# A change to a kernel

A Trainium2 kernel in Tile. Each change is traced through the code before it is run; then its result is given, and at the end why.

## The reference

~~~python
import numpy as np
import jax
import jax.numpy as jnp
def _softmax(x, axis=-1):
    return jax.nn.softmax(x, axis=axis)
def _gelu(x):
    return jax.nn.gelu(x, approximate=True)
def _silu(x):
    return jax.nn.silu(x)
def _sigmoid(x):
    return jax.nn.sigmoid(x)
def _layernorm(x, axis=-1, eps=1e-05):
    m = jnp.mean(x, axis=axis, keepdims=True)
    v = jnp.var(x, axis=axis, keepdims=True)
    return (x - m) / jnp.sqrt(v + eps)
def _scatter_add(tgt, idx, src, axis=0):
    return tgt.at[idx].add(src)
def _segment_sum(src, seg, n):
    return jax.ops.segment_sum(src, seg, n)
kernel_name = 'mk_macaron_d1_jaxref_r8_c379bd'
def setup_inputs(seed: int=0):
    np.random.seed(seed)
    _w = jnp.asarray
    def _L0_attn_setup():
        import jax, jax.numpy as jnp
        import numpy as np
        import math
        DIM = 128
        NUM_HEADS = 16
        HEAD_DIM = DIM // NUM_HEADS
        MAX_BIAS = 8.0
        SCALE = HEAD_DIM ** (-0.5)
        def _alibi_slopes(n):
            def pow2(n):
                start = 2.0 ** (-2.0 ** (-(math.log2(n) - 3)))
                return [start * start ** i for i in range(n)]
            if math.log2(n).is_integer():
                return pow2(n)
            c = 2 ** math.floor(math.log2(n))
            return pow2(c) + _alibi_slopes(2 * c)[0::2][:n - c]
        def _rotate_half(t):
            t1, t2 = jnp.split(t, 2, axis=-1)
            return jnp.concatenate([-t2, t1], axis=-1)
        key = jax.random.key(seed)
        k1, k2, k3, k4 = jax.random.split(key, 4)
        B, N, C = (2, 256, DIM)
        x = jax.random.normal(k1, (B, N, C), dtype=jnp.float32)
        qkv_w = jax.random.normal(k2, (3 * C, C), dtype=jnp.float32) * C ** (-0.5)
        proj_w = jax.random.normal(k3, (C, C), dtype=jnp.float32) * C ** (-0.5)
        proj_b = jax.random.normal(k4, (C,), dtype=jnp.float32) * 0.01
        slopes = jnp.asarray(np.array(_alibi_slopes(NUM_HEADS), dtype=np.float32))
        return {'x': x, 'qkv_w': qkv_w, 'proj_w': proj_w, 'proj_b': proj_b, 'slopes': slopes}
    _L0_attn_in = _L0_attn_setup()
    def _L0_ffn_setup():
        import jax, jax.numpy as jnp
        import numpy as np
        D = 128
        F = 352
        E = 8
        TOP_K = 2
        key = jax.random.key(seed)
        ks = jax.random.split(key, 6)
        std = 0.02
        x = jax.random.normal(ks[0], (2, 256, D), dtype=jnp.float32)
        router_w = jax.random.normal(ks[1], (D, E), dtype=jnp.float32) * std
        w1 = jax.random.normal(ks[2], (E, D, F), dtype=jnp.float32) * std
        v1 = jax.random.normal(ks[3], (E, D, F), dtype=jnp.float32) * std
        w2 = jax.random.normal(ks[4], (E, F, D), dtype=jnp.float32) * std
        bias = jnp.zeros((D,), dtype=jnp.float32)
        return {'x': x, 'router_w': router_w, 'w1': w1, 'v1': v1, 'w2': w2, 'bias': bias}
    _L0_ffn_in = _L0_ffn_setup()
    _d = {'L0_attn_x': _L0_attn_in['x'], 'L0_attn_qkv_w': _L0_attn_in['qkv_w'], 'L0_attn_proj_w': _L0_attn_in['proj_w'], 'L0_attn_proj_b': _L0_attn_in['proj_b'], 'L0_attn_slopes': _L0_attn_in['slopes'], 'L0_ffn_router_w': _L0_ffn_in['router_w'], 'L0_ffn_w1': _L0_ffn_in['w1'], 'L0_ffn_v1': _L0_ffn_in['v1'], 'L0_ffn_w2': _L0_ffn_in['w2'], 'L0_ffn_bias': _L0_ffn_in['bias']}
    _x0 = _d['L0_attn_x']
    _d['L0_attn_x'] = jax.random.normal(jax.random.fold_in(jax.random.key(seed), 1), (8, 256, 128), dtype=_x0.dtype)
    del _x0
    return _d
def reference(L0_attn_x, L0_attn_qkv_w, L0_attn_proj_w, L0_attn_proj_b, L0_attn_slopes, L0_ffn_router_w, L0_ffn_w1, L0_ffn_v1, L0_ffn_w2, L0_ffn_bias):
    def _L0_attn_ref(x, qkv_w, proj_w, proj_b, slopes):
        import jax, jax.numpy as jnp
        import numpy as np
        import math
        DIM = 128
        NUM_HEADS = 16
        HEAD_DIM = DIM // NUM_HEADS
        MAX_BIAS = 8.0
        SCALE = HEAD_DIM ** (-0.5)
        def _alibi_slopes(n):
            def pow2(n):
                start = 2.0 ** (-2.0 ** (-(math.log2(n) - 3)))
                return [start * start ** i for i in range(n)]
            if math.log2(n).is_integer():
                return pow2(n)
            c = 2 ** math.floor(math.log2(n))
            return pow2(c) + _alibi_slopes(2 * c)[0::2][:n - c]
        def _rotate_half(t):
            t1, t2 = jnp.split(t, 2, axis=-1)
            return jnp.concatenate([-t2, t1], axis=-1)
        B, N, C = x.shape
        H, D = (NUM_HEADS, HEAD_DIM)
        qkv = (x @ qkv_w.T).reshape(B, N, 3, H, D).transpose(2, 0, 3, 1, 4)
        q, k, v = (qkv[0], qkv[1], qkv[2])
        inv_freq = 1.0 / 10000.0 ** (jnp.arange(0, D, 2, dtype=jnp.float32) / D)
        freqs = jnp.arange(N, dtype=jnp.float32)[:, None] * inv_freq[None, :]
        sin = jnp.tile(jnp.sin(freqs), (1, 2))
        cos = jnp.tile(jnp.cos(freqs), (1, 2))
        q = q * cos + _rotate_half(q) * sin
        k = k * cos + _rotate_half(k) * sin
        attn = jnp.einsum('bhqd,bhkd->bhqk', q, k) * SCALE
        pos = jnp.arange(N, dtype=jnp.float32)
        diff = pos[None, :] - pos[:, None]
        diff = jnp.where(diff > 0, 0.0, diff)
        alibi = diff[None, :, :] * slopes[:, None, None] * MAX_BIAS
        attn = attn + alibi[None]
        w = jax.nn.softmax(attn, axis=-1)
        out = jnp.einsum('bhqk,bhkd->bhqd', w, v)
        out = out.transpose(0, 2, 1, 3).reshape(B, N, C)
        return out @ proj_w.T + proj_b
    def _L0_ffn_ref(x, router_w, w1, v1, w2, bias):
        import jax, jax.numpy as jnp
        import numpy as np
        D = 128
        F = 352
        E = 8
        TOP_K = 2
        B, S, d = x.shape
        xt = x.reshape(B * S, d)
        scores = jax.nn.softmax(xt @ router_w, axis=-1)
        expert_weights, expert_idx = jax.lax.top_k(scores, TOP_K)
        h = jax.nn.gelu(jnp.einsum('td,edf->tef', xt, w1), approximate=False) * jnp.einsum('td,edf->tef', xt, v1)
        y = jnp.einsum('tef,efd->ted', h, w2)
        yk = jnp.take_along_axis(y, expert_idx[:, :, None], axis=1)
        out = jnp.sum(expert_weights[:, :, None] * yk, axis=1) + bias
        return out.reshape(B, S, d)
    x = L0_attn_x
    x = x + 0.5 * _L0_ffn_ref(_layernorm(x, axis=-1), L0_ffn_router_w, L0_ffn_w1, L0_ffn_v1, L0_ffn_w2, L0_ffn_bias)
    x = x + _L0_attn_ref(_layernorm(x, axis=-1), L0_attn_qkv_w, L0_attn_proj_w, L0_attn_proj_b, L0_attn_slopes)
    x = x + 0.5 * _L0_ffn_ref(_layernorm(x, axis=-1), L0_ffn_router_w, L0_ffn_w1, L0_ffn_v1, L0_ffn_w2, L0_ffn_bias)
    return x
_drawn_inputs = setup_inputs
def setup_inputs(seed=0):
    import zlib
    import numpy as np
    out = dict(_drawn_inputs(seed))
    spreads = {'L0_ffn_bias': (0.0, 0.1)}
    factors = {'L0_attn_proj_b': 5.756,
     'L0_ffn_router_w': 8.0,
     'L0_ffn_w1': 8.0,
     'L0_ffn_v1': 8.0,
     'L0_ffn_w2': 8.0}
    for name, (base, spread) in spreads.items():
        noise = np.random.default_rng([zlib.crc32(name.encode()), seed]).standard_normal(out[name].shape)
        drawn = base * np.exp(spread * noise) if base else spread * noise
        out[name] = jnp.asarray(drawn.astype(out[name].dtype))
    for name, factor in factors.items():
        out[name] = (out[name] * factor).astype(out[name].dtype)
    return out
~~~

## The kernel

This version passes the check below. Lines that stand in the diff are not repeated here, as marked.

~~~python
from contextlib import ExitStack
import concourse.bass as bass
import concourse.tile as tile
from concourse import mybir
from concourse.masks import make_identity
from concourse._compat import with_exitstack
F32 = mybir.dt.float32
I32 = mybir.dt.int32
AF = mybir.ActivationFunctionType
ALU = mybir.AluOpType
AX = mybir.AxisListType
P = 128
# ... lines 13 to 26 stand in the diff
    tc: tile.TileContext,
    x: bass.AP,
    qkv_wT: bass.AP,
    proj_wT: bass.AP,
    proj_b: bass.AP,
    slopes: bass.AP,
    router_w: bass.AP,
    w1: bass.AP,
    v1: bass.AP,
    w2: bass.AP,
    bias: bass.AP,
    rope: bass.AP,
    out: bass.AP,
):
    nc = tc.nc
    xf = x.rearrange("b (n p) d -> p (b n) d", p=P)
    of = out.rearrange("b (n p) d -> p (b n) d", p=P)
    const = ctx.enter_context(tc.tile_pool(name="const", bufs=1))
    res = ctx.enter_context(tc.tile_pool(name="res", bufs=1))
    work = ctx.enter_context(tc.tile_pool(name="work", bufs=2))
    PS = bass.MemoryType.PSUM
# ... lines 48 to 53 stand in the diff
        nc.sync.dma_start(t, xf[:, b * TT : (b + 1) * TT, :])
# ... lines 55 to 75 stand in the diff
    nc.sync.dma_start(pwT, proj_wT)
    cs = const.tile([P, 2, 2, 2, HD], F32, name="cs")
    nc.sync.dma_start(cs, rope.rearrange("(n p) a b d -> p n a b d", p=P))
    nc.sync.dma_start(pb, proj_b.partition_broadcast(P))
    nc.sync.dma_start(sl, slopes.partition_broadcast(P))
    ident = const.tile([P, P], F32, name="ident")
    make_identity(nc, ident)
    eps = const.tile([P, 1], F32, name="eps")
    nc.vector.memset(eps, LN_EPS)
    tri = const.tile([P, E, E], F32, name="tri")
    nc.gpsimd.memset(tri, 1.0)
    nc.gpsimd.affine_select(
# ... lines 88 to 93 stand in the diff
        nc.gpsimd.memset(t, 0.0)
        qkpad.append(t)
    vpad = []
    for i in range(3):
        t = const.tile([P, 2, H, 32], F32, tag=f"vp{i}", name=f"vp{i}")
# ... lines 99 to 114 stand in the diff
        for g in gens:
            for _ in g:
                pass
    def ln_stats(xt, tag):
        st = work.tile([P, TT, 6], F32, tag="st", name=f"st_{tag}")
        mv = work.tile([P, TT, 2], F32, tag="mv", name=f"mv_{tag}", bufs=4)
        for t in range(TT):
            nc.vector.bn_stats(st[:, t, :], xt[:, t, :])
            nc.vector.bn_aggr(mv[:, t, :], st[:, t, :])
        rs = work.tile([P, TT], F32, tag="rs", name=f"rs_{tag}", bufs=4)
        nc.scalar.activation(rs, mv[:, :, 1], AF.Sqrt, bias=eps)
        return mv, rs
    def ln_apply(xt, stats, xn, xnT, tag):
        mv, rs = stats
        nc.vector.reciprocal(rs, rs)
        for t in range(TT):
            nc.vector.tensor_scalar(
                xn[:, t, :], xt[:, t, :], mv[:, t, 0:1], rs[:, t : t + 1],
                ALU.subtract, ALU.mult,
            )
        yield
        pt = ps_b.tile([P, TB], F32, tag="B", name=f"lnT_{tag}")
        for t in range(TT):
            nc.tensor.transpose(pt[:, t * P : (t + 1) * P], xn[:, t, :], ident)
# ... lines 139 to 145 stand in the diff
        yield
        mx = work.tile([P, TT], F32, tag="r_mx", name=f"r_mx_{tag}")
        sc = work.tile([P, TT, E], F32, tag="r_sc", name=f"r_sc_{tag}")
        sm = work.tile([P, TT], F32, tag="r_sm", name=f"r_sm_{tag}")
        full = [P, TT, E]
        nc.vector.tensor_reduce(mx, pl, AX.X, ALU.max)
        nc.vector.tensor_tensor(sc, pl, mx.unsqueeze(2).to_broadcast(full), ALU.subtract)
        nc.scalar.activation(sc, sc, AF.Exp)
        yield
        nc.vector.tensor_reduce(sm, sc, AX.X, ALU.add)
        nc.vector.reciprocal(sm, sm)
        nc.vector.tensor_tensor(sc, sc, sm.unsqueeze(2).to_broadcast(full), ALU.mult)
        yield
        quad = [P, TT, E, E]
        other = sc.unsqueeze(2).to_broadcast(quad)
        own = sc.unsqueeze(3).to_broadcast(quad)
        gt = work.tile(quad, F32, tag="r_gt", name=f"r_gt_{tag}")
        eq = work.tile(quad, F32, tag="r_eq", name=f"r_eq_{tag}")
        nc.vector.tensor_tensor(gt, other, own, ALU.is_gt)
        nc.vector.tensor_tensor(eq, other, own, ALU.is_equal)
        nc.vector.tensor_tensor(eq, eq, tri.unsqueeze(1).to_broadcast(quad), ALU.mult)
        yield
# ... lines 168 to 275 stand in the diff
            x1b[b], x1, pb.unsqueeze(1).to_broadcast([P, TT, D]), ALU.add
# ... lines 277 to 283 stand in the diff
        blk, off = s // 2, (s % 2) * SEQ
        qT = work.tile([P, 4, SEQ], F32, tag="qT", name=f"qT_{s}")
        kT = work.tile([P, 4, SEQ], F32, tag="kT", name=f"kT_{s}")
        vs = vpad[s % 3]
        seqs[s] = (qT, kT, vs)
        pads = []
        for t in range(2):
            pq = ps_c.tile([P, 3 * D], F32, tag="C", name=f"qkv_{s}_{t}")
            nc.tensor.matmul(
                pq, an[blk][:, off + t * P : off + (t + 1) * P], qkvT, start=True, stop=True
            )
            yield
            nc.scalar.copy(
                vs[:, t, :, 0:HD], pq[:, 2 * D :].rearrange("p (h d) -> p h d", d=HD)
            )
            qk = pq[:, : 2 * D].rearrange("p (a h d) -> p a h d", a=2, d=HD)
            t1 = work.tile([P, 2, H, HD], F32, tag="t1", name=f"t1_{s}_{t}")
            t2 = work.tile([P, 2, H, HD], F32, tag="t2", name=f"t2_{s}_{t}")
            def tab(i, d0, d1):
                return cs[:, t, i, :, d0:d1].unsqueeze(2).to_broadcast([P, 2, H, d1 - d0])
            h2 = HD // 2
            nc.vector.tensor_tensor(t1, qk, tab(0, 0, HD), ALU.mult)
            nc.vector.tensor_tensor(t2[:, :, :, 0:h2], qk[:, :, :, h2:HD], tab(1, 0, h2), ALU.mult)
            nc.vector.tensor_tensor(t2[:, :, :, h2:HD], qk[:, :, :, 0:h2], tab(1, h2, HD), ALU.mult)
            pad = qkpad[t]
            nc.gpsimd.tensor_tensor(pad[:, :, :, 0:HD], t1, t2, ALU.add)
            pads.append(pad)
            yield
        for a, dst in ((0, qT), (1, kT)):
            for g2 in range(2):
                pt = ps_b.tile([P, 2, SEQ], F32, tag="B", name=f"qkT_{s}_{a}_{g2}")
                for gi in range(2):
                    g = g2 * 2 + gi
                    for t in range(2):
                        nc.tensor.transpose(
                            pt[:, gi, t * P : (t + 1) * P],
                            pads[t][:, a, g * 4 : (g + 1) * 4, :].rearrange("p h d -> p (h d)"),
                            ident,
                        )
                if g2 == 0:
                    nc.scalar.copy(dst[:, 0:2, :], pt)
                else:
                    nc.vector.tensor_copy(dst[:, 2:4, :], pt)
                yield
    def scores(s, g, st):
        qT, kT, _ = seqs[s]
        ps = [
            ps_a.tile([P, 2, SEQ], F32, tag="A", name=f"s_{s}_{g}_{j}") for j in range(4)
        ]
        for qb in range(2):
            for j in range(4):
                r = slice(32 * j, 32 * j + HD)
                nc.tensor.matmul(
                    ps[j][:, qb, :], qT[r, g, qb * P : (qb + 1) * P], kT[r, g, :],
                    start=True, stop=True,
                )
# ... lines 340 to 355 stand in the diff
        return es
    def turn(s, g, es):
        ets = []
        for j in range(4):
            pt = ps_b.tile([P, 2, SEQ], F32, tag="B", name=f"eT_{s}_{g}_{j}")
            for kc in range(2):
                for qb in range(2):
                    nc.tensor.transpose(
                        pt[:, kc, qb * P : (qb + 1) * P],
                        es[j][:, qb, kc * P : (kc + 1) * P], ident,
                    )
            et = work.tile([P, 2, SEQ], F32, tag="et", name=f"et_{s}_{g}_{j}", bufs=8)
            if j % 2:
                nc.scalar.copy(et, pt)
            else:
                nc.vector.tensor_copy(et, pt)
            ets.append(et)
        return ets
    def values(s, g, ets):
        _, _, vs = seqs[s]
        po = ps_c.tile([P, SEQ], F32, tag="C", name=f"o_{s}_{g}")
        for kc in range(2):
            for j in range(4):
                nc.tensor.matmul(
                    po[32 * j : 32 * (j + 1), :], vs[:, kc, 4 * g + j, :], ets[j][:, kc, :],
                    start=(kc == 0), stop=(kc == 1),
                )
        oT = work.tile([P, SEQ], F32, tag="og", name=f"og_{s}_{g}")
        nc.scalar.copy(oT, po)
        return oT
    def normalize(s, g, oT, st):
        if g == 0:
            st["o"] = work.tile([P, 2, D], F32, tag="o", name=f"os_{s}")
        pt = ps_b.tile([P, 2, 4, 32], F32, tag="B", name=f"ogT_{s}_{g}")
        for qb in range(2):
            nc.tensor.transpose(
                pt[:, qb, :, :].rearrange("p j d -> p (j d)"), oT[:, qb * P : (qb + 1) * P], ident
            )
        rs = work.tile([P, 2, 4], F32, tag="ars", name=f"ars_{s}_{g}")
        nc.vector.reciprocal(rs, pt[:, :, :, HD])
        w = 4 * HD
        nc.vector.tensor_tensor(
            st["o"][:, :, g * w : (g + 1) * w].rearrange("p q (j d) -> p q j d", d=HD),
            pt[:, :, :, 0:HD], rs.unsqueeze(3).to_broadcast([P, 2, 4, HD]), ALU.mult,
        )
    x2 = {}
    def att_post(s, st):
        blk, t0 = s // 2, (s % 2) * 2
        if t0 == 0:
            x2[blk] = res.tile([P, TT, D], F32, tag=f"x0_{blk}", name=f"x2_{blk}")
        o = st["o"]
        pt = ps_b.tile([P, SEQ], F32, tag="B", name=f"oT_{s}")
        for qb in range(2):
            nc.tensor.transpose(pt[:, qb * P : (qb + 1) * P], o[:, qb, :], ident)
        oT = work.tile([P, SEQ], F32, tag="oT", name=f"oTs_{s}")
        nc.scalar.copy(oT, pt)
        yield
        pp = ps_c.tile([P, 2, D], F32, tag="C", name=f"pr_{s}")
        for qb in range(2):
            nc.tensor.matmul(
                pp[:, qb, :], oT[:, qb * P : (qb + 1) * P], pwT, start=True, stop=True
            )
        nc.vector.tensor_tensor(
# ... lines 419 to 435 stand in the diff
                side.pop(0)
            if not side:
                return
    steps = [(s, g) for s in range(NB) for g in range(4)]
    st, turned, summed, es = {}, {}, {}, {}
    for n in range(len(steps) + 3):
        nxt = None
        if n < len(steps):
            s, g = steps[n]
# ... lines 445 to 450 stand in the diff
        if n - 3 in summed:
            s, g = steps[n - 3]
            normalize(s, g, summed.pop(n - 3), st[s])
            if g == 3:
                side.append(att_post(s, st[s]))
                if s % 2 == 1:
                    side.append(block_post(s // 2))
        if n - 2 in turned:
            s, g = steps[n - 2]
            summed[n - 2] = values(s, g, turned.pop(n - 2))
        if n - 1 in es:
            s, g = steps[n - 1]
            turned[n - 1] = turn(s, g, es.pop(n - 1))
        advance(4)
        if n < len(steps) and steps[n][1] == 3 and steps[n][0] + 1 < NB:
            run(prep)
# ... lines 467 to 477 stand in the diff
    fr = (np.arange(SEQ, dtype=np.float32)[:, None] * inv[None, :]).astype(np.float64)
    sin, cos = np.sin(fr), np.cos(fr)
    cos = np.concatenate([cos, cos], axis=1)
    sin = np.concatenate([-sin, sin], axis=1)
    scale = HD ** -0.5
    table = np.stack(
        [np.stack([cos * scale, cos], axis=1), np.stack([sin * scale, sin], axis=1)], axis=1
    )
    return np.ascontiguousarray(table.astype(np.float32))
def kernel(**inputs):
    import numpy as np
    import concourse.bacc as bacc
    from concourse.bass_utils import run_bass_kernel_spmd
    nc = bacc.Bacc("TRN2", target_bir_lowering=False, num_devices=1)
    given = {k: np.asarray(v) for k, v in inputs.items()}
    laid = {
        "x": given["L0_attn_x"],
        "qkv_wT": given["L0_attn_qkv_w"].T,
        "proj_wT": given["L0_attn_proj_w"].T,
        "proj_b": given["L0_attn_proj_b"],
        "slopes": given["L0_attn_slopes"],
        "router_w": given["L0_ffn_router_w"],
        "w1": given["L0_ffn_w1"],
        "v1": given["L0_ffn_v1"],
        "w2": given["L0_ffn_w2"],
        "bias": given["L0_ffn_bias"],
        "rope": _rope(),
    }
    arrays, args = {}, []
    for name, a in laid.items():
        a = np.ascontiguousarray(a)
        arrays[f"in_{name}_dram"] = a
        args.append(
            nc.dram_tensor(
                f"in_{name}_dram", a.shape, mybir.dt.from_np(a.dtype), kind="ExternalInput"
            ).ap()
        )
    args.append(nc.dram_tensor("out_0_dram", (NB, SEQ, D), F32, kind="ExternalOutput").ap())
    with tile.TileContext(nc) as tc:
        tile_macaron(tc, *args)
    r = run_bass_kernel_spmd(nc, [arrays], core_ids=[0])
    return r.results[0]["out_0_dram"]
~~~

## The check

Each version is built for the chip and then run in the instruction-level simulator with its race detector on. The run must end, and the outputs must be finite and agree with the reference within bounds. A version can fail by a data race, a semaphore race, a deadlock, NaN or inf, wrong values, a read of memory that it has not written, or a refusal by the build. The simulator fills memory that was never written with NaN and refuses most reads of bytes that still belong to an earlier tile. Tile gives a tile its slot at its first write; tiles of one tag take their slots in the order in which the code first writes them, while other ready work may be reordered; a deadlock over slots is found when the kernel is built. The race detector takes semaphore waits and drains, with what follows from them, as order. Queue order serves between TensorE's matmuls and transposes, except in the row-tile case below; on another engine it does not order a compute instruction's write after an earlier compute instruction's read, whatever the distance. It also counts as data races, when nothing orders them, two engines on one PSUM bank and 32-partition quadrant, reads included; two matmuls from different row tiles of one tiling mode into one bank and quadrant; and two Pool instructions in which different Q7 cores both read or both write the same 16 partitions, the cores being counted from each operand's start partition. A wait on an engine's compute instruction covers its earlier compute instructions. Most reads of SBUF or PSUM bytes last written under another tensor's name are refused, padding included.

## Change 1, to the kernel above

~~~diff
--- before.py
+++ after.py
@@ -13,14 +13,17 @@
 D = 128
 E = 8
 F = 352
-FC = [(0, 128), (128, 128), (256, 96)]
 NB, SEQ = 8, 256
 NBLK = 4
 TT = 4
 TB = TT * P
 H, HD = 16, 8
 LN_EPS = 1e-5
-LAG = 2
+C2 = 118
+WW = 2 * F + 3 * D
+REG = NB * SEQ
+NT = (2 * NB * SEQ + E * (P - 1)) // P
+ROWS = E * REG + NT * P
 @with_exitstack
 def tile_macaron(
     ctx: ExitStack,
@@ -48,6 +51,7 @@
     ps_a = ctx.enter_context(tc.tile_pool(name="ps_a", bufs=4, space=PS))
     ps_b = ctx.enter_context(tc.tile_pool(name="ps_b", bufs=2, space=PS))
     ps_c = ctx.enter_context(tc.tile_pool(name="ps_c", bufs=2, space=PS))
+    dram = ctx.enter_context(tc.tile_pool(name="dram", bufs=1, space=bass.MemoryType.DRAM))
     xs0 = []
     for b in range(NBLK):
         t = res.tile([P, TT, D], F32, tag=f"x0_{b}", name=f"x0_{b}")
@@ -55,21 +59,21 @@
         xs0.append(t)
     rw = const.tile([P, E], F32, name="rw")
     nc.scalar.dma_start(rw, router_w)
-    w1s = const.tile([P, E, F], F32, name="w1s")
-    v1s = const.tile([P, E, F], F32, name="v1s")
-    w2s = const.tile([P, E, len(FC), D], F32, name="w2s")
+    wall = const.tile([P, E, WW], F32, name="wall")
     hb = const.tile([P, D], F32, name="hb")
     pb = const.tile([P, D], F32, name="pb")
     sl = const.tile([P, H], F32, name="sl")
+    nc.gpsimd.memset(wall[:, :, 2 * F + 2 * D :], 0.0)
+    nc.scalar.dma_start(hb, bias.partition_broadcast(P))
     for e in range(E):
-        nc.sync.dma_start(w1s[:, e, :], w1[e])
-        nc.scalar.dma_start(v1s[:, e, :], v1[e])
-        nc.sync.dma_start(
-            w2s[:, e, 0:2, :], w2[e, 0:256, :].rearrange("(c p) d -> p c d", p=P)
-        )
-        nc.scalar.dma_start(w2s[:96, e, 2, :], w2[e, 256:F, :])
-        if e == 0:
-            nc.scalar.dma_start(hb, bias.partition_broadcast(P))
+        nc.sync.dma_start(wall[:, e, 0:F], w1[e])
+        nc.scalar.dma_start(wall[:, e, F : 2 * F], v1[e])
+    for e in range(E):
+        for c in range(3):
+            n = min(C2, F - C2 * c)
+            nc.sync.dma_start(
+                wall[:n, e, 2 * F + c * D : 2 * F + (c + 1) * D], w2[e, C2 * c : C2 * c + n, :]
+            )
     qkvT = const.tile([P, 3 * D], F32, name="qkvT")
     nc.sync.dma_start(qkvT, qkv_wT)
     pwT = const.tile([P, D], F32, name="pwT")
@@ -88,6 +92,34 @@
         out=tri, in_=tri, compare_op=ALU.is_gt, fill=0.0, base=0,
         pattern=[[1, E], [-1, E]], channel_multiplier=0,
     )
+    before = const.tile([P, P], F32, name="before")
+    nc.gpsimd.memset(before, 1.0)
+    nc.gpsimd.affine_select(
+        out=before, in_=before, compare_op=ALU.is_gt, fill=0.0, base=0,
+        pattern=[[1, P]], channel_multiplier=-1,
+    )
+    ones = const.tile([P, P], F32, name="ones")
+    nc.gpsimd.memset(ones, 1.0)
+    def counting(shape, pattern, name):
+        ci = const.tile(shape, I32, name=f"{name}_i")
+        nc.gpsimd.iota(ci, pattern=pattern, base=0, channel_multiplier=0)
+        cf = const.tile(shape, F32, name=name)
+        nc.vector.tensor_copy(cf, ci)
+        return cf
+    regions = counting([P, E], [[REG, E]], "regions")
+    steps128 = counting([P, E, 16], [[0, E], [P, 16]], "steps128")
+    tiles = counting([P, NT, E], [[1, NT], [0, E]], "tiles")
+    upto = const.tile([P, E, E], F32, name="upto")
+    nc.gpsimd.memset(upto, 1.0)
+    nc.gpsimd.affine_select(
+        out=upto, in_=upto, compare_op=ALU.is_ge, fill=0.0, base=0,
+        pattern=[[1, E], [-1, E]], channel_multiplier=0,
+    )
+    hs = []
+    for i in range(3):
+        t = const.tile([P, 3 * C2], F32, tag=f"h{i}", name=f"h{i}")
+        nc.gpsimd.memset(t[:, F:], 0.0)
+        hs.append(t)
     qkpad = []
     for i in range(2):
         t = const.tile([P, 2, H, 32], F32, tag=f"qkp{i}", name=f"qkp{i}")
@@ -99,16 +131,17 @@
         nc.gpsimd.memset(t, 0.0)
         nc.gpsimd.memset(t[:, :, :, HD : HD + 1], 1.0)
         vpad.append(t)
-    alibi = const.tile([P, H, 2, SEQ], F32, name="alibi")
+    strip = SEQ + P
+    alibi = const.tile([P, H, strip], F32, name="alibi")
     def build_alibi():
-        di = work.tile([P, 2, SEQ], I32, tag="di", name="di", bufs=1)
-        nc.gpsimd.iota(di, pattern=[[-P, 2], [1, SEQ]], base=0, channel_multiplier=-1)
-        df = work.tile([P, 2, SEQ], F32, tag="df", name="df", bufs=1)
+        di = work.tile([P, strip], I32, tag="di", name="di", bufs=1)
+        nc.gpsimd.iota(di, pattern=[[1, strip]], base=-P, channel_multiplier=-1)
+        df = work.tile([P, strip], F32, tag="df", name="df", bufs=1)
         nc.vector.tensor_copy(df, di)
         nc.vector.tensor_scalar(df, df, 0.0, None, ALU.min)
         for h in range(H):
             nc.gpsimd.tensor_scalar(
-                alibi[:, h, :, :], df, sl[:, h : h + 1], 8.0, ALU.mult, ALU.mult
+                alibi[:, h, :], df, sl[:, h : h + 1], 8.0, ALU.mult, ALU.mult
             )
             yield
     def run(*gens):
@@ -139,7 +172,14 @@
         yield
         nc.scalar.copy(xnT, pt)
         yield
-    def route(xnT, wt, tag):
+    class Part:
+        def __init__(self, i):
+            self.i = i
+            self.xs = dram.tile([ROWS, D], F32, tag=f"xs{i}", name=f"xs{i}")
+            self.ys = dram.tile([ROWS, D], F32, tag=f"ys{i}", name=f"ys{i}")
+            self.next = regions
+            self.table = None
+    def route(part, b, xn, xnT, io, tag):
         pl = ps_c.tile([P, TT, E], F32, tag="C", name=f"rl_{tag}")
         for t in range(TT):
             nc.tensor.matmul(pl[:, t, :], xnT[:, t * P : (t + 1) * P], rw, start=True, stop=True)
@@ -168,108 +208,180 @@
         nc.vector.tensor_tensor(gt, gt, eq, ALU.add)
         rank = work.tile(full, F32, tag="r_rank", name=f"r_rank_{tag}")
         nc.vector.tensor_reduce(rank, gt, AX.X, ALU.add)
-        nc.vector.scalar_tensor_tensor(wt, rank, 1.5, sc, ALU.is_lt, ALU.mult)
-        yield
+        both = work.tile(full, F32, tag="r_both", name=f"r_both_{tag}")
+        nc.vector.tensor_scalar(both, rank, 1.5, None, ALU.is_lt)
+        pick = work.tile([P, 2, TT, E], F32, tag="r_pick", name=f"r_pick_{tag}")
+        for k in range(2):
+            nc.vector.tensor_scalar(pick[:, k], rank, float(k), None, ALU.is_equal)
+        yield
+        pp = ps_c.tile([P, 2, TT, E], F32, tag="C", name=f"rp_{tag}")
+        nc.tensor.matmul(pp[:, 0], before, both, start=True, stop=True)
+        nc.tensor.matmul(pp[:, 1], ones, both, start=True, stop=True)
+        upon = work.tile([P, TT + 1, E], F32, tag="r_upon", name=f"r_upon_{tag}", bufs=3)
+        for t in range(TT):
+            nc.vector.tensor_tensor(
+                upon[:, t + 1], part.next if t == 0 else upon[:, t], pp[:, 1, t], ALU.add
+            )
+        row = work.tile(full, F32, tag="r_row", name=f"r_row_{tag}")
+        nc.vector.tensor_tensor(row[:, 0], pp[:, 0, 0], part.next, ALU.add)
+        nc.vector.tensor_tensor(row[:, 1:], pp[:, 0, 1:], upon[:, 1:TT], ALU.add)
+        part.next = upon[:, TT]
+        yield
+        prod = work.tile([P, 2, TT, E], F32, tag="r_prod", name=f"r_prod_{tag}")
+        pair = [P, 2, TT, E]
+        nc.vector.tensor_tensor(prod, pick, row.unsqueeze(1).to_broadcast(pair), ALU.mult)
+        with nc.allow_low_precision("whole numbers below 2**24"):
+            nc.vector.tensor_reduce(io["row"], prod, AX.X, ALU.add)
+        for k in range(2):
+            for t in range(TT):
+                ins = nc.gpsimd.indirect_dma_start(
+                    out=part.xs, in_=xn[:, t, :], in_offset=None,
+                    out_offset=bass.IndirectOffsetOnAxis(ap=io["row"][:, k, t : t + 1], axis=0),
+                )
+                apart(ins, f"xs{part.i}")
+        yield
+        prod = work.tile([P, 2, TT, E], F32, tag="r_prod", name=f"r_prodw_{tag}")
+        nc.vector.tensor_tensor(prod, pick, sc.unsqueeze(1).to_broadcast(pair), ALU.mult)
+        nc.vector.tensor_reduce(io["wt"], prod, AX.X, ALU.add)
+        yield
+    def apart(ins, group):
+        tc.declare_no_dep(ins.ins, group=group, reason="rows of their own")
+        tc.add_to_no_dep_group(group, ins.ins)
     def ffn_in(i, b):
         return dict(
-            xn=res.tile([P, TT, D], F32, tag=f"xn_{b}", name=f"xn{i}_{b}"),
-            xnT=res.tile([P, TB], F32, tag=f"xnT_{b}", name=f"xnT{i}_{b}"),
-            wt=res.tile([P, TT, E], F32, tag=f"wt_{b}", name=f"wt{i}_{b}"),
+            row=res.tile([P, 2, TT], I32, tag=f"row_{b}", name=f"row{i}_{b}"),
+            wt=res.tile([P, 2, TT], F32, tag=f"wt_{b}", name=f"wt{i}_{b}"),
             xb=res.tile([P, TT, D], F32, tag=f"xb_{b}", name=f"xb{i}_{b}"),
         )
-    def ffn_prep(i, b, xt, stats, io):
+    def ffn_prep(part, b, xt, stats, io):
+        i = part.i
         nc.gpsimd.tensor_tensor(
             io["xb"], xt, hb.unsqueeze(1).to_broadcast([P, TT, D]), ALU.add
         )
-        yield from ln_apply(xt, stats, io["xn"], io["xnT"], f"f{i}_{b}")
-        yield from route(io["xnT"], io["wt"], f"f{i}_{b}")
-    def scaled(i, b, e, io):
-        xw = work.tile([P, TT, D], F32, tag="et", name=f"xw{i}_{b}_{e}", bufs=8)
-        nc.gpsimd.tensor_tensor(
-            xw, io["xn"], io["wt"][:, :, e].unsqueeze(2).to_broadcast([P, TT, D]), ALU.mult
-        )
-        yield
-        pt = ps_b.tile([P, TB], F32, tag="B", name=f"xwT{i}_{b}_{e}")
+        xn = res.tile([P, TT, D], F32, tag=f"xn_{b}", name=f"xn{i}_{b}")
+        xnT = work.tile([P, TB], F32, tag="et", name=f"xnT{i}_{b}", bufs=8)
+        yield from ln_apply(xt, stats, xn, xnT, f"f{i}_{b}")
+        yield from route(part, b, xn, xnT, io, f"f{i}_{b}")
+    def make_table(part):
+        i = part.i
+        cnt = work.tile([P, E], F32, tag="t_cnt", name=f"t_cnt{i}")
+        nc.vector.tensor_tensor(cnt, part.next, regions, ALU.subtract)
+        more = work.tile([P, E, 16], F32, tag="t_more", name=f"t_more{i}", bufs=1)
+        nc.vector.tensor_tensor(
+            more, cnt.unsqueeze(2).to_broadcast([P, E, 16]), steps128, ALU.is_gt
+        )
+        nt = work.tile([P, E], F32, tag="t_nt", name=f"t_nt{i}")
+        nc.vector.tensor_reduce(nt, more, AX.X, ALU.add)
+        acc = work.tile([P, E, E], F32, tag="t_acc", name=f"t_acc{i}", bufs=1)
+        nc.vector.tensor_tensor(
+            acc, upto, nt.unsqueeze(1).to_broadcast([P, E, E]), ALU.mult
+        )
+        end = work.tile([P, E], F32, tag="t_end", name=f"t_end{i}")
+        nc.vector.tensor_reduce(end, acc, AX.X, ALU.add)
+        past = work.tile([P, NT, E], F32, tag="t_past", name=f"t_past{i}", bufs=1)
+        wide = [P, NT, E]
+        nc.vector.tensor_tensor(past, tiles, end.unsqueeze(1).to_broadcast(wide), ALU.is_ge)
+        eid = work.tile([P, NT], F32, tag="t_eid", name=f"t_eid{i}")
+        nc.vector.tensor_reduce(eid, past, AX.X, ALU.add)
+        nc.vector.tensor_tensor(past, past, nt.unsqueeze(1).to_broadcast(wide), ALU.mult)
+        first = work.tile([P, NT], F32, tag="t_first", name=f"t_first{i}")
+        nc.vector.tensor_reduce(first, past, AX.X, ALU.add)
+        nc.vector.tensor_tensor(first, tiles[:, :, 0], first, ALU.subtract)
+        nc.vector.tensor_scalar(first, first, float(P), None, ALU.mult)
+        table = work.tile([P, 2, NT], I32, tag="table", name=f"table{i}")
+        nc.vector.scalar_tensor_tensor(
+            table[:, 0], eid, float(REG), first, ALU.mult, ALU.add
+        )
+        nc.vector.tensor_scalar(table[:, 1], eid, float(E - 1), float(WW), ALU.min, ALU.mult)
+        part.table = table
+    def ffn(part):
+        i = part.i
+        make_table(part)
+        flat = wall.rearrange("p e w -> p (e w)")
+        rows, xts, hts, ws = {}, {}, {}, {}
+        def load(j):
+            rows[j] = nc.sync.value_load(
+                part.table[0:1, 0, j : j + 1], min_val=0, max_val=ROWS - P
+            )
+            xr = work.tile([P, D], F32, tag="xr", name=f"xr{i}_{j}", bufs=8)
+            nc.sync.dma_start(xr, part.xs[bass.ds(rows[j], P), :])
+            return xr
+        xrs = {j: load(j) for j in range(4)}
+        def turn_x(j):
+            pt = ps_b.tile([P, P], F32, tag="B", name=f"xT{i}_{j}")
+            nc.tensor.transpose(pt, xrs.pop(j), ident)
+            xts[j] = work.tile([P, P], F32, tag="xT", name=f"xTs{i}_{j}", bufs=3)
+            nc.scalar.copy(xts[j], pt)
+            ws[j] = nc.tensor.value_load(
+                part.table[0:1, 1, j : j + 1], min_val=0, max_val=(E - 1) * WW
+            )
+        def hidden(j):
+            xT = xts.pop(j)
+            pg = ps_a.tile([P, F], F32, tag="A", name=f"g{i}_{j}")
+            pv = ps_a.tile([P, F], F32, tag="A", name=f"v{i}_{j}")
+            nc.tensor.matmul(pg, xT, flat[:, bass.ds(ws[j], F)], start=True, stop=True)
+            nc.tensor.matmul(pv, xT, flat[:, bass.ds(ws[j] + F, F)], start=True, stop=True)
+            gs = work.tile([P, F], F32, tag="wide", name=f"gs{i}_{j}", bufs=8)
+            nc.scalar.activation(gs, pg, AF.Gelu)
+            nc.vector.tensor_tensor(hs[j % 3][:, :F], gs, pv, ALU.mult)
+        def turn_h(j):
+            pt = ps_b.tile([P, 3, P], F32, tag="B", name=f"hT{i}_{j}")
+            for c in range(3):
+                nc.tensor.transpose(pt[:C2, c, :], hs[j % 3][:, c * C2 : (c + 1) * C2], ident)
+            hts[j] = work.tile([P, 3, P], F32, tag="wide", name=f"hTs{i}_{j}", bufs=8)
+            nc.vector.tensor_copy(hts[j][:C2], pt[:C2])
+        def second(j):
+            py = ps_c.tile([P, D], F32, tag="C", name=f"y{i}_{j}")
+            for c in range(3):
+                nc.tensor.matmul(
+                    py, hts[j][:C2, c, :], flat[:C2, bass.ds(ws[j] + 2 * F + c * D, D)],
+                    start=(c == 0), stop=(c == 2),
+                )
+            yo = work.tile([P, D], F32, tag="yo", name=f"yo{i}_{j}", bufs=4)
+            nc.scalar.activation(yo, py, AF.Copy, scale=0.5)
+            apart(nc.sync.dma_start(part.ys[bass.ds(rows[j], P), :], yo), f"ys{i}")
+        for j in range(NT + 3):
+            if j + 4 < NT:
+                xrs[j + 4] = load(j + 4)
+            if j < NT:
+                turn_x(j)
+            if 0 <= j - 1 < NT:
+                hidden(j - 1)
+            if 0 <= j - 2 < NT:
+                turn_h(j - 2)
+            if 0 <= j - 3 < NT:
+                second(j - 3)
+    def ffn_sum(part, b, io, to):
+        i = part.i
+        yg = [
+            work.tile([P, TT, D], F32, tag="et", name=f"yg{i}_{b}_{k}", bufs=8) for k in range(2)
+        ]
         for t in range(TT):
-            nc.tensor.transpose(pt[:, t * P : (t + 1) * P], xw[:, t, :], ident)
-        xwT = work.tile([P, TB], F32, tag="et", name=f"xwTs{i}_{b}_{e}", bufs=8)
-        nc.scalar.copy(xwT, pt)
-        yield xwT
-    def ffn(i, ios, post, side):
-        units = [(b, e) for b in range(NBLK) for e in range(E)]
-        ahead = {}
-        def start(n):
-            if n < len(units):
-                b, e = units[n]
-                ahead[n] = scaled(i, b, e, ios[b])
-                next(ahead[n])
-        pend, posts, yts = [], [], {}
-        def second():
-            b, e, c, ht = pend.pop(0)
-            n = FC[c][1]
-            nc.tensor.matmul(
-                yts[b], w2s[:n, e, c, :], ht[:n, :],
-                start=(e == 0 and c == 0), stop=(e == E - 1 and c == len(FC) - 1),
-            )
-            if e == E - 1 and c == len(FC) - 1:
-                posts.append(post(b, yts.pop(b)))
-        start(0)
-        xwT = next(ahead.pop(0))
-        start(1)
-        for n, (b, e) in enumerate(units):
-            io = ios[b]
-            nxt = None
-            if e == 0:
-                yts[b] = ps_c.tile([P, TB], F32, tag="C", name=f"yT{i}_{b}")
-            for c, (f0, fn) in enumerate(FC):
-                pg = ps_a.tile([P, TB], F32, tag="A", name=f"g{i}_{b}_{e}_{c}")
-                pv = ps_a.tile([P, TB], F32, tag="A", name=f"v{i}_{b}_{e}_{c}")
-                nc.tensor.matmul(
-                    pg[:fn, :], w1s[:, e, f0 : f0 + fn], io["xnT"], start=True, stop=True
-                )
-                nc.tensor.matmul(
-                    pv[:fn, :], v1s[:, e, f0 : f0 + fn], xwT, start=True, stop=True
-                )
-                gs = work.tile([P, TB], F32, tag="mid", name=f"gs{i}_{b}_{e}_{c}", bufs=4)
-                nc.scalar.activation(gs[:fn, :], pg[:fn, :], AF.Gelu)
-                ht = work.tile([P, TB], F32, tag="wide", name=f"ht{i}_{b}_{e}_{c}", bufs=8)
-                nc.vector.tensor_tensor(ht[:fn, :], gs[:fn, :], pv[:fn, :], ALU.mult)
-                pend.append((b, e, c, ht))
-                if c == 1 and n + 1 < len(units):
-                    nxt = next(ahead.pop(n + 1))
-                if len(pend) > LAG:
-                    second()
-                for g in list(posts):
-                    if next(g, "end") == "end":
-                        posts.remove(g)
-                side()
-            start(n + 2)
-            xwT = nxt
-        while pend:
-            second()
-        run(*posts)
-    def ffn_sum(i, b, yT, xb, to):
-        ys = work.tile([P, TB], F32, tag="et", name=f"ys{i}_{b}", bufs=8)
-        nc.scalar.activation(ys, yT, AF.Copy, scale=0.5)
-        yield
-        pt = ps_b.tile([P, TT, D], F32, tag="B", name=f"yt{i}_{b}")
+            for k in range(2):
+                nc.gpsimd.indirect_dma_start(
+                    out=yg[k][:, t, :], out_offset=None, in_=part.ys,
+                    in_offset=bass.IndirectOffsetOnAxis(ap=io["row"][:, k, t : t + 1], axis=0),
+                )
+        yield
         for t in range(TT):
-            nc.tensor.transpose(pt[:, t, :], ys[:, t * P : (t + 1) * P], ident)
-        yield
-        nc.vector.tensor_tensor(to, pt, xb, ALU.add)
-        yield
+            for k in range(2):
+                nc.vector.scalar_tensor_tensor(
+                    to[:, t, :], yg[k][:, t, :], io["wt"][:, k, t : t + 1],
+                    io["xb"][:, t, :] if k == 0 else to[:, t, :], ALU.mult, ALU.add,
+                )
+            if t % 2:
+                yield
     ios = [ffn_in(0, b) for b in range(NBLK)]
     nc.vector.tensor_scalar(hb, hb, 0.5, None, ALU.mult)
-    stats = [ln_stats(xs0[b], f"f0_{b}") for b in range(NBLK)]
-    run(ffn_prep(0, 0, xs0[0], stats[0], ios[0]))
-    def beside():
-        for b in range(1, NBLK):
-            yield from ffn_prep(0, b, xs0[b], stats[b], ios[b])
-        yield from build_alibi()
+    part0 = Part(0)
+    for b in range(NBLK):
+        run(ffn_prep(part0, b, xs0[b], ln_stats(xs0[b], f"f0_{b}"), ios[b]))
+    ffn(part0)
+    run(build_alibi())
     x1b, an = {}, {}
-    def post1(b, yT):
+    def post1(b):
         x1 = work.tile([P, TT, D], F32, tag="x1", name=f"x1_{b}")
-        yield from ffn_sum(0, b, yT, ios[b]["xb"], x1)
+        yield from ffn_sum(part0, b, ios[b], x1)
         x1b[b] = res.tile([P, TT, D], F32, tag=f"xb_{b}", name=f"x1b_{b}")
         an[b] = res.tile([P, TB], F32, tag=f"xnT_{b}", name=f"anT_{b}")
         nc.gpsimd.tensor_tensor(
@@ -277,7 +389,7 @@
         )
         st = ln_stats(x1, f"a_{b}")
         yield
-        xn = work.tile([P, TT, D], F32, tag="an", name=f"an_{b}")
+        xn = work.tile([P, TT, D], F32, tag="et", name=f"an_{b}", bufs=8)
         yield from ln_apply(x1, st, xn, an[b], f"a_{b}")
     seqs = {}
     def att_prep(s):
@@ -340,16 +452,15 @@
         es = []
         for j in range(4):
             h = 4 * g + j
-            neg = work.tile([P, 2, SEQ], F32, tag="mid", name=f"neg_{s}_{h}", bufs=4)
             ex = work.tile([P, 2, SEQ], F32, tag="wide", name=f"ex_{s}_{h}", bufs=8)
             for qb in range(2):
                 nc.vector.tensor_tensor_reduce(
-                    out=neg[:, qb, :], in0=ps[j][:, qb, :], in1=alibi[:, h, qb, :],
+                    out=ex[:, qb, :], in0=ps[j][:, qb, :], in1=alibi[:, h, P * (1 - qb) : P * (1 - qb) + SEQ],
                     scale=-1.0, scalar=3.0e38, op0=ALU.add, op1=ALU.min,
                     accum_out=st["least"][:, qb, h : h + 1],
                 )
                 nc.scalar.activation(
-                    ex[:, qb, :], neg[:, qb, :], AF.Exp,
+                    ex[:, qb, :], ex[:, qb, :], AF.Exp,
                     bias=st["least"][:, qb, h : h + 1], scale=-1.0,
                 )
             es.append(ex)
@@ -419,17 +530,15 @@
             x2[blk][:, t0 : t0 + 2, :], pp, x1b[blk][:, t0 : t0 + 2, :], ALU.add
         )
         yield
-    ios2 = []
+    ios2, part1 = [], Part(1)
     def block_post(b):
         st = ln_stats(x2[b], f"f1_{b}")
         ios2.append(ffn_in(1, b))
         yield
-        yield from ffn_prep(1, b, x2[b], st, ios2[b])
-    first = beside()
-    ffn(0, ios, post1, lambda: next(first, None))
-    run(first)
-    run(att_prep(0))
-    side = []
+        yield from ffn_prep(part1, b, x2[b], st, ios2[b])
+    posts = [post1(b) for b in range(NBLK)]
+    run(posts[0], att_prep(0))
+    side = posts[1:]
     def advance(n):
         for _ in range(n):
             while side and next(side[0], "end") == "end":
@@ -445,6 +554,7 @@
             if g == 0:
                 st[s] = dict(least=work.tile([P, 2, H], F32, tag="least", name=f"least_{s}"))
                 if s + 1 < NB:
+                    run(posts[(s + 1) // 2])
                     nxt = att_prep(s + 1)
                     side.insert(0, nxt)
             es[n] = scores(s, g, st[s])
@@ -467,11 +577,11 @@
         if nxt is not None:
             prep = nxt
     run(*side)
-    def post2(b, yT):
+    ffn(part1)
+    for b in range(NBLK):
         y = work.tile([P, TT, D], F32, tag="x1", name=f"y_{b}")
-        yield from ffn_sum(1, b, yT, ios2[b]["xb"], y)
+        run(ffn_sum(part1, b, ios2[b], y))
         nc.sync.dma_start(of[:, b * TT : (b + 1) * TT, :], y)
-    ffn(1, ios2, post2, lambda: None)
 def _rope():
     import numpy as np
     inv = (1.0 / 10000.0 ** (np.arange(0, HD, 2, dtype=np.float32) / np.float32(HD))).astype(np.float32)
~~~

### Trace

1. Hunks in order.
- Constants: `FC` and `LAG` go. `C2=118`, `WW=704+384=1088`, `REG=2048`, `NT=(4096+1016)//128=39` and `ROWS=16384+4992=21376` arrive.
- A DRAM pool `dram` is added.
- `w1s`, `v1s` and `w2s` become `wall`, with its third w2 chunk memset to 0.
- New consts: `before`, `ones`, `regions`, `steps128`, `tiles`, `upto`, and `h0..h2` with columns 352..353 zeroed.
- `alibi` shrinks to a 384-wide strip.
- `Part` holds DRAM tiles `xs` and `ys`. `route` ranks tokens, computes rows and scatters `xn` into `xs`.
- `ffn_in` and `ffn_prep` change: `row` is added, and `xnT` moves to tag "et".
- `make_table` and `ffn` are new: dynamic loads, weights at register offsets, and a store to `ys`. `ffn_sum` gathers from `ys`.
- `an` moves to "et". `neg` goes and `ex` is used in place.
- The schedule of posts and the final loop change.

2. Weights. `w2` chunks cover rows 0..117, 118..235 and 236..351, the last with n=116. Rows 116 and 117 of chunk 2 are read by `flat[:C2, ...]`. They were written by `nc.gpsimd.memset(wall[:, :, 2 * F + 2 * D :], 0.0)`. The matching hidden columns 352 and 353 come from `memset(t[:, F:], 0.0)`, so 0 meets 0. `pt[:C2, c, :]` is written for all three c before `hts[j][:C2]` is copied. All bytes have writers.

3. Alibi strip. The value at column c is min(c-128-p, 0). For qb=0 the slice starts at 128 and gives k-p. For qb=1 it starts at 0 and gives k-128-p, where the query is 128+p. Both agree with the old table. The largest slice ends at 384, the strip's width. `ex` is written by the reduce and then by Exp over the same elements, so a dependency on the same tile orders them.

4. Routing arithmetic. `before[p, c]` keeps 1 where c-p>0, so the matmul counts earlier partitions p<c. `ones` gives the totals. For t=0 `upon[:,1] = part.next + total0`, for t=3 `upon[:,4]` is the end, and `row[:,1:]` uses `upon[:,1:4]`. Each expert's tokens take consecutive rows from e*2048. The ranks of ties are separated by `tri`, so two distinct experts are picked and every scatter row is unique. `pp` takes two finished matmul groups in disjoint columns of one bank, with no accumulation open across them. `upon` has bufs=3, and `part.next` keeps one live while the next is written, which fits.

5. Do the no-dep scatters race? `apart` removes edges only inside group `xs0`. Its writers have disjoint rows by step 4. The load from `part.xs` is not added to the group, so it keeps its edges to the scatters. `ys` stores use rows[j]..rows[j]+127, distinct per j by step 6, and the gathers stay outside the group.

6. Table. `cnt > 0,128,...,1920` gives nt=ceil(cnt/128), at most 16. `upto` keeps f<=e, so `end` is the inclusive prefix. For tile j, eid counts experts whose end<=j, and first=(j - tiles of those)*128. At j=0 with nonempty expert 0, eid=0 and row 0. In the middle, with ends 5 and 9, j=6 gives eid=1 and first=128, so row 2176. Past the last tile, eid=8 and row=16384+(j-total)*128. With total t<39 the last is 16384+(38-t)*128, inside ROWS-P=21248. The weight offset is clamped to 7*1088. Addresses are in bounds.

7. Who writes the rows that `load` reads? `nc.sync.dma_start(xr, part.xs[bass.ds(rows[j], P), :])` always takes 128 whole rows. The only writers of `xs` are the indirect scatters, 2*4 per block, 4 blocks, 128 rows each: 4096 rows in all. `self.xs = dram.tile([ROWS, D], ...)` has no clearing write in `Part`, and none stands in the diff. `ffn` reads 39*128=4992 rows, all distinct. So 896 rows read were never written, whatever the routing. For a count of 500, say, the expert's fourth tile reads rows 384..511 and 12 were never scattered. If the total is below 39, whole tiles at row 16384 and up are never written.

8. Could those rows be harmless? They are not gathered, since `io["row"]` names only scattered rows. If a transpose only moves data, each bad token keeps to its own column, and `hidden` and `second` keep it to its own row. That protects the final output, but not the read: the DMA takes bytes nothing wrote, which the simulator holds as NaN. If no check refused the reads, `nc.tensor.transpose(pt, xrs.pop(j), ident)` would then feed NaN to TensorE, and Gelu and `yo` would carry it on. No mask stands between. For part 1, `xs1` is a separate tag and is equally unwritten.

9. Remaining places. Tag "et" holds 8 slots: one suspended `post1` keeps two `yg` or one `an`, `turn` keeps four live, and a preparation needs at most one, giving at most 7. "wide" needs 8 for two steps of `ex`, as before. In `ffn`, `xr` holds 5 of 8, `xT` 2 of 3, and "wide" 2. PSUM banks are 4+2+2=8, and `pt` at 3*128*4=1536 bytes and `pg` at 1408 fit a bank each. `wall` is 34816 bytes, the size of the three old weight tiles, while `alibi` falls by 8192 and "mid" by 8192; space does not grow much. `iota` and the integer `io["row"]` deal with whole numbers under 2^24, inside the fp32-exact range the Trainium skill gives for VectorE ("VectorE: DVE Perf Modes").

10. Weighing. Arithmetic, addresses, slots and the order of scatter and load hold. The certain fault is the 896 never-written rows of `xs0` read by `ffn(part0)`, met before any output. It appears first as an uninitialised read; the same bytes would show as NaN one instruction later, which makes E the near alternative. The forecast is a failure by a read of unwritten memory. What keeps a pass possible is that the final sums never use those rows.

Verdict before the run: it reads memory that it has not written, or goes out of bounds (chance of passing: 14 in 100).

### Result

The version produced NaN or inf.

~~~text
NonfiniteError: xs0_202 has 10752 nan elements, 65.625%
~~~

## Trying a fix

Step 7 found it. The message's 10752 NaN elements at 65.625% make a 128 by 128 read of `xs0` with 84 unscattered rows and 44 scattered ones. Both `Part` objects need `xs` cleared before their scatters; `ys` is gathered only at rows that `second` stores.

~~~diff
--- before.py
+++ after.py
@@ -178,4 +178,10 @@
             self.xs = dram.tile([ROWS, D], F32, tag=f"xs{i}", name=f"xs{i}")
             self.ys = dram.tile([ROWS, D], F32, tag=f"ys{i}", name=f"ys{i}")
+            zero = work.tile([P, D], F32, tag="et", name=f"zero{i}", bufs=8)
+            nc.vector.memset(zero, 0.0)
+            nc.sync.dma_start(
+                self.xs[:, :].rearrange("(n p) d -> p n d", p=P),
+                zero.unsqueeze(1).to_broadcast([P, ROWS // P, D]),
+            )
             self.next = regions
             self.table = None
~~~

ROWS is 167 times 128, so the DMA clears every row that `load` can name, and zero rows stay finite through both products. It is outside the no-dependency group, so the scatters should wait for it. It takes one existing "et" slot and about 1336 data descriptors per engine. The risks are the broadcast source, an edge from the clear that only the first scatter keeps, and a hidden second fault in the gathers or register offsets. Chance of passing: 70 in 100.

The patched version passed the check.

The run confirms that clearing both `xs` tiles passes; it was not run on a chip. The patch cures the fault: every row that `load` can name is defined, in both parts. It writes all 21376 rows of each `xs`, where 896 of the rows read lacked a writer. The pass does not show whether every scatter keeps its own edge to the clear. `ys` needs no clearing, as its gathers name stored rows.

## Why change 1 failed

The deciding rule is the check's own: memory that was never written holds NaN, and a load must not take it, whether or not its values reach the output. Before the change the lines were protected because nothing was staged in DRAM: `ffn` multiplied `io["xnT"]` and `xwT`, tiles that were written whole on chip, with no padding rows.

Chip harm is unclear. No `io["row"]` names a padding row, and the weight matmuls of `hidden` and `second` keep each token in its own row. The Trainium skill ("TensorE: Matmul & The Clock Gate") gives a transpose as `in.T @ identity`; whether a leftover NaN would spread through it to valid tokens was not run.

The trace in hindsight. The cause was right, but the outcome forecast was not: an unwritten-memory refusal was forecast, and a NaN check reported.

Step 7 decided it; its 4992, 4096 and 896 recount correctly.

Step 10 is false in "It appears first as an uninitialised read; the same bytes would show as NaN one instruction later". The message counts NaN in `xs0` itself, the source of the load, with no separate refusal.

Step 8's path through the transpose, Gelu and `yo` was not seen in a run. The patched version passed with one more tile per part in tag "et", so no slot deadlock arose there, but step 9's "at most 7" remains an estimate.

The patched version's pass bears out the routing, the table arithmetic and the gathers of steps 4 to 6 on the inputs checked.

To carry over. When a change scatters rows into a fresh DRAM tile and reads them back in fixed blocks, count rows written against rows read, including partly filled and spare blocks. That the final gather skips the padding does not make loading it pass this check.
